# A change to a kernel

A Trainium2 kernel in raw Bass. Each change is traced through the code before it is run; then its result is given, and at the end why.

## The inputs

From the reference program:

~~~python
kernel_name = 'mk_decoder_postln_d1_seqx_r2_33f22c'
~~~

The reference program's inputs, by name, type and shape:

~~~text
x: float32 [8, 100, 512]
ctx_1024: float32 [8, 722, 512]
L0_attn_key: float32 [1024, 4, 512]
L0_attn_value: float32 [1024, 4, 512]
L0_attn_u_w: float32 [1024, 512]
L0_attn_u_b: float32 [1024]
L0_attn_v_w: float32 [1024, 512]
L0_attn_v_b: float32 [1024]
L0_attn_o_w: float32 [512, 1024]
L0_attn_o_b: float32 [512]
L0_attn_pos: float32 [8, 1023]
L0_attn_zero: float32 [8, 1]
L0_attn_neg: float32 [8, 1023]
L0_xattn_Wq: float32 [512, 512]
L0_xattn_bq: float32 [512]
L0_xattn_Wk: float32 [512, 512]
L0_xattn_bk: float32 [512]
L0_xattn_Wv: float32 [512, 512]
L0_xattn_bv: float32 [512]
L0_xattn_Wo: float32 [512, 512]
L0_xattn_bo: float32 [512]
L0_ffn_W1: float32 [8, 2048, 512]
L0_ffn_W2: float32 [8, 512, 2048]
L0_ffn_Wr: float32 [8, 512]
~~~

## The kernel

This version passes the check below. Parts that the changes do not touch are left out, as marked.

~~~python
from collections import namedtuple
import numpy as np
import concourse.bass as bass
from concourse import mybir
F32 = mybir.dt.float32
F32R = mybir.dt.float32r
I32 = mybir.dt.int32
ALU = mybir.AluOpType
ACT = mybir.ActivationFunctionType
AX = mybir.AxisListType.X
P = 128
N, L, D = 8, 100, 512
T = N * L
HT = T // 2
KD = D // P
TILES = -(-T // P)
FULL = T // P
LAST = T - FULL * P
F1 = 2 * D
MH = F1 // P
BS = P // N
AH, AD = 16, 32
HB = AH * L // 2
G4 = AH // 4
E, DFF = 8, 2048
CAPS = (240, 240, 240, 240, 240, 184, 152, 128)
CMAX = CAPS[0]
CT = -(-CMAX // P)
CE = CAPS[1]
LATE = (2, 5, 3, 6, 4, 7)
FINAL = len(LATE) - 1
CF = CAPS[LATE[FINAL]]
MAX_OVER = 7
POS1 = MAX_OVER + 1
STEPS_OVER = -(-(T - min(CAPS)) // CE)
LATE_ROW = [(POS1 + 1) * CE + sum(CAPS[s] for s in LATE[:n]) for n in range(len(LATE))]
ROW_F = LATE_ROW[FINAL]
ROW_L = LATE_ROW[FINAL - 1]
CL = CAPS[LATE[FINAL - 1]]
OFF = [0, POS1 * CE] + [LATE_ROW[LATE.index(s)] for s in range(2, E)]
assert POS1 * CE % P == 0
ROWS = -(-(ROW_F + CF) // P) * P
# ... lines 43 to 48 stand in the diff
FIRST_RANKED = TILES - 2
WO_FROM = 3
WARM = 8
WARM_LAST = 5
WARM_RANK = 9
WARM_SLOT = 3
WARM_ROWS = 12
WARM_FILL = 8
WARM_DRAIN = 4
WARM_TURNED = 4
WARM_SPLIT = 3
SHARE_IN = 2
HELD = (1, 3)
SHORT = (3,)
OUT_BANK = (5, 6, 7, 0, 1, 2, 3)
ON_POOL = (0, 2, 4)
MASKED = -1e30
V0, U0, U1, V1, O0, O1, WK, CTX0, CTX1, WQ, WV, WO = range(12)
FIRST = 12
ORDER = [(1, 0), (1, 1), (2, 0), (1, 2), (2, 1), (1, 3), (2, 2), (2, 3)]
PER = len(ORDER)
EXTRA = 2
FIRST_LOOP = FIRST + PER - 1
TURN = [(1, 0), (2, 3), (1, 1), (2, 0), (1, 2), (2, 1), (1, 3), (2, 2)]
LATE_PIECES = len(LATE) * PER + 1
assert FIRST % RING == 0 and PER % RING == 0
Late = namedtuple("Late", "n")
def rows(t):
    return min(P, T - t * P)
def decoder_layer(nc, x_tok, x_feat, pieces, ffn_pieces, u_b, v_b, o_b, mix_taps, bq, bk, bv_bo,
                  router_w, out):
    routed = nc.dram_tensor("routed", (ROWS, D), F32, kind="Internal").ap()
    expert_out = nc.dram_tensor("expert_out", (ROW_L + 1, D), F32, kind="Internal").ap()
    late_out = nc.dram_tensor("late_out", (CL + 1, D), F32, kind="Internal").ap()
    top = [-(-nc.sbuf_base // 64) * 64]
    def sb(name, shape, dt=F32, offset=None):
        if offset is None:
            offset = top[0]
            top[0] += -(-int(np.prod(shape[1:])) * 4 // 32) * 32
        return nc.alloc_sbuf_tensor_at(name, list(shape), dt, offset=offset)
    FEAT = KD * T * 4
    raw = [sb(f"raw{i}", [P, 2048]) for i in range(RING)]
    whi = [sb(f"whi{i}", [P, 2048], F32R) for i in range(RING)]
    wlo = [sb(f"wlo{i}", [P, 2048], F32R) for i in range(RING)]
    region_a = top[0]
    xf_hi = sb("xf_hi", [P, KD, T], F32R)
    xf_lo = sb("xf_lo", [P, KD, T], F32R)
    region_b = top[0]
    gated0_hi = sb("gated0_hi", [P, KD, T], F32R)
    gated0_lo = sb("gated0_lo", [P, KD, T], F32R)
    region_c = top[0]
    u_feat = sb("u_feat", [P, KD, T])
    v_tok = sb("v_tok", [P, TILES, 512])
    x = sb("x", [P, TILES, D])
    gated1_hi = sb("gated1_hi", [P, KD, T], F32R, region_a)
    gated1_lo = sb("gated1_lo", [P, KD, T], F32R, region_a + FEAT)
    k_feat = sb("k_feat", [P, KD, T], F32, region_a)
    q_feat = sb("q_feat", [P, KD, T], F32, region_a + FEAT)
    x2_feat = sb("x2_feat", [P, KD, T], F32, region_a)
    squares = sb("squares", [P, TILES, D], F32, region_b)
    diag = sb("diag", [P, T], F32, region_b + TILES * D * 4)
    probs = sb("probs", [L, 2, AH * L], F32, region_b)
    probs_t = sb("probs_t", [L, 2, 2, HB], F32, region_b + 2 * AH * L * 4)
    x_f = sb("x_f", [P, KD, T], F32, region_c)
    x1_hi = sb("x1_hi", [P, KD, T], F32R, region_c)
    x1_lo = sb("x1_lo", [P, KD, T], F32R, region_c + FEAT)
    att_hi = sb("att_hi", [P, KD, T], F32R, region_c)
    att_lo = sb("att_lo", [P, KD, T], F32R, region_c + FEAT)
    moe_top = [region_a]
    def sb_moe(name, shape, dt=F32):
        o = moe_top[0]
        moe_top[0] += int(np.prod(shape[1:])) * 4
        assert moe_top[0] <= region_c
        return sb(name, shape, dt, o)
    xg = sb_moe("xg", [P, CT, D])
    xg_cat = sb_moe("xg_cat", [P, KD, 2, CMAX], F32R)
    hidden = sb_moe("hidden", [P, 2, 4, CMAX])
    h_cat = sb_moe("h_cat", [P, 2, 2, 4, CMAX], F32R)
    h_hi, h_lo = h_cat[:, 0], h_cat[:, 1]
    cross = sb_moe("cross", [P, 2, 2, CMAX])
# ... lines 129 to 131 left out
    pick_buf = [sb_moe(f"pick{i}", [P, D]) for i in range(4)]
# ... lines 133 to 147 left out
    before = sb("before", [P, P])
# ... lines 149 to 174 left out
    less_mean = sb("less_mean", [P, TILES])
# ... lines 176 to 242 left out
    pick_buf += [sb_router(f"pick{i}", [P, D]) for i in range(4, NPICK)]
# ... lines 244 to 288 left out
    share_done, final_read, final_split, add_mm = (sem(s) for s in
                                                   ("share_done", "final_read", "final_split", "add_mm"))
# ... lines 291 to 294 left out
    mean3, ssq_done, std3, rstd3_done, out_done = (sem(s) for s in
                                                   ("mean3", "ssq_done", "std3", "rstd3_done", "out_done"))
# ... lines 297 to 368 left out
    with nc.Block() as block:
# ... lines 370 to 463 left out
        def _(pool):
# ... lines 465 to 551 left out
            for i, (t, c) in enumerate(PICKS):
# ... lines 553 to 557 left out
                if i >= NPICK:
                    pool.wait_ge(share_done, i - NPICK + 1)
                pool.indirect_dma_start(
                    out=pick_buf[i % NPICK][0:rows(t), :], out_offset=None, in_=late_out if c == 2 else expert_out,
                    in_offset=bass.IndirectOffsetOnAxis(ap=(from1, from2, from_l)[c][0:rows(t), t:t + 1], axis=0))\
                    .then_inc(pick_in[i % NPICK], 16)
            for t in ON_POOL:
                a = x[0:rows(t), t, :]
                pool.wait_ge(rstd3_done, t + 1)
                pool.tensor_scalar(a, a, less_mean[0:rows(t), t:t + 1], rstd3[0:rows(t), t:t + 1], ALU.add, ALU.mult)\
                    .then_inc(out_ready_pool, 1)
        @block.scalar
        def _(act):
# ... lines 571 to 582 left out
            def u_silu(g, n):
# ... lines 584 to 586 left out
                act.activation(a, a, ACT.Silu, bias=ub_col[:, 4 * g + j:4 * g + j + 1]).then_inc(u_act, 1)
# ... lines 588 to 599 left out
            for t in range(TILES):
                r = rows(t)
                act.activation(squares[0:r, t, :], x[0:r, t, :], ACT.Square, accum_out=scale_col[0:r, t:t + 1])\
# ... lines 603 to 635 left out
            for t in range(TILES):
                r = rows(t)
                act.wait_ge(var1, t + 1)
                act.activation(std[0:r, t % 2:t % 2 + 1], mv[0:r, t % 2, 1:2], ACT.Sqrt,
                               bias=eps_col[0:r, :]).then_inc(std1, 1)
            split_hi(CTX1)
            def kq(i):
# ... lines 643 to 649 left out
                act.activation(to, frm, ACT.Identity, bias=(bq_col if c else bk_col)[:, j:j + 1])\
# ... lines 651 to 708 left out
            def normalise(t, factors, done):
                r, b = rows(t), t % 2
                act.wait_ge(factors, t + 1)
                act.activation(x[0:r, t, :], x[0:r, t, :], ACT.Identity, bias=shift[0:r, b:b + 1],
# ... lines 713 to 715 left out
            for t in range(TILES):
                r = rows(t)
                act.wait_ge(var2, t + 1)
                act.activation(std[0:r, t % 2:t % 2 + 1], mv[0:r, t % 2, 1:2], ACT.Sqrt,
                               bias=eps_col[0:r, :]).then_inc(std2, 1)
# ... lines 721 to 800 left out
                hidden_silu(g, q, 0)
                cross_half(g, q, 1)
                if turn:
                    xg_halves(after(g))
                hidden_silu(g, q, 1)
            def short_units(g, q, turn=False):
                c = cap(g)
                cross_half(g, q, 0)
                cross_half(g, q, 1)
                if turn:
                    xg_halves(after(g))
                hidden_silu(g, q, 0)
                hidden_silu(g, q, 1)
                act.wait_ge(*counted(h_act, g, 8, 2 * q + 2, blocks))
                act.wait_ge(*counted(g2_mm, g, 4, q - 1, blocks))
                act.activation(h_hi[:, q % 2, :, 0:c], hidden[:, q % 2, :, 0:c], ACT.Copy)\
                   .then_inc(signal(h_split_hi, g), 1)
            def share_out():
                act.wait_ge(share_mm, 1)
                act.activation(share_t[0:CF, :], bank[0:CF, 6:8, :].rearrange("p b c -> p (b c)")[:, 0:T], ACT.Copy)\
                   .then_inc(share_out_done, 1)
            def block_of(g, share=False):
                hi_ahead(g, 0)
                units(g, 0)
                if not is_first(g):
                    hi_ahead(g, 1)
                    results_behind(g)
                hi_ahead(g, 2)
                units(g, 1)
                if held(g, 1):
                    results_turned(g)
                hi_ahead(g, 3)
                if share:
                    share_out()
                hi_ahead(g, 4)
                units(g, 2)
                hi_ahead(g, 5)
                if held(g):
                    cross_half(g, 3, 0)
                    hi_ahead(g, 6)
                    hidden_silu(g, 3, 0)
                    cross_half(g, 3, 1)
                    xg_halves(after(g))
                    hidden_silu(g, 3, 1)
                else:
                    hi_ahead(g, 6)
                    units(g, 3, turn=True)
                hi_ahead(g, 7)
            def short_block(g, final=False):
                hi_ahead(g, 0)
                short_units(g, 0)
                hi_ahead(g, 1)
                results_behind(g)
                hi_ahead(g, 2)
                short_units(g, 1)
                hi_ahead(g, 3)
                hi_ahead(g, 4)
                short_units(g, 2)
                hi_ahead(g, 5)
                short_units(g, 3, turn=not final)
                if not final:
                    hi_ahead(g, 6)
                    hi_ahead(g, 7)
            xg_halves(0)
            stream_hi(FIRST + 2)
            block_of(0)
            act.wait_ge(filled, POS1 * CE // P * 16 + 16)
            blocks = act.value_load(n_over_blocks[0:1, 0:1], min_val=0, max_val=MAX_OVER) + 2
            with act.Fori(1, blocks) as g:
                block_of(g)
            for n in range(FINAL):
                if n in SHORT:
                    short_block(Late(n))
                else:
                    block_of(Late(n), n == SHARE_IN)
            short_block(Late(FINAL), final=True)
            act.activation(std3_col[:, 0:1], eps_col[:], ACT.Sqrt)
            act.wait_ge(y_out[1], rows_out(FINAL))
            act.wait_ge(final_mm, 1)
            act.activation(final_hi[0:CF, :], bank[0:CF, 4, :], ACT.Copy).then_inc(final_read, 1)
# ... lines 881 to 887 stand in the diff
                               bias=eps_col[0:r, :]).then_inc(std3, 1)
        @block.vector
        def _(dve):
            steps = [0]
            def link(ins):
                steps[0] += 1
                ins.then_inc(dve_step, 1)
                dve.wait_ge(dve_step, steps[0])
            def f(ap):
                return ap.bitcast(F32)
            def split_lo(i):
                dve.wait_ge(w_hi, i + 1)
                dve.tensor_tensor(wlo[i % RING][:], raw[i % RING][:], f(whi[i % RING][:]), ALU.subtract)\
                   .then_inc(w_lo, 1)
            def x_lo(c):
                ks, cols = X_PARTS[c]
                dve.wait_ge(xf_hi_done, c + 1)
                dve.tensor_tensor(xf_lo[:, ks, cols], x_f[:, ks, cols], f(xf_hi[:, ks, cols]), ALU.subtract)\
                   .then_inc(xf_lo_done, 1)
            def v_scale(g, t):
                r = rows(t)
                dve.wait_ge(v_mm, TILES * g + t + 1)
                if g and t == 0:
                    dve.wait_ge(y_mm, 4)
                dve.scalar_tensor_tensor(v_tok[0:r, t, :], bank[0:r, v_bank(g, t), :],
                                         scale_col[0:r, t:t + 1], v_bias[0:r, g * 512:(g + 1) * 512],
                                         ALU.mult, ALU.add).then_inc(v_biased, 1)
            def u_scale(g, n):
                j, hf = n // 2, n % 2
                cols = slice(hf * HT, (hf + 1) * HT)
                dve.wait_ge(u_mm, 8 * g + n + 1)
                if g:
                    dve.wait_ge(y_lo, j + 1)
                dve.tensor_tensor(u_feat[:, j, cols], bank[:, n % 4, 0:HT], scale_row[:, cols], ALU.mult)\
                   .then_inc(u_scaled, 1)
            def gate(g, j):
                hi, lo = (gated1_hi, gated1_lo) if g else (gated0_hi, gated0_lo)
                a = 6 if j % 2 == 0 else 4
                dve.wait_ge(y_mm, 4 * g + j + 1)
                dve.wait_ge(u_act, 8 * g + 2 * j + 2)
                for b_, c0 in ((a, 0), (a + 1, 512)):
                    u = u_feat[:, j, c0:min(c0 + 512, T)]
                    ins = dve.tensor_tensor(u, bank[:, b_, 0:u.shape[1]], u, ALU.mult)
                ins.then_inc(y_gated, 1)
                dve.wait_ge(y_hi, 4 * g + j + 1)
                dve.tensor_tensor(lo[:, j, :], u_feat[:, j, :], f(hi[:, j, :]), ALU.subtract).then_inc(y_lo, 1)
            for k in range(KD):
                x_lo(k)
                dve.wait_ge(*((v0_hi, k + 1) if k < KD - 1 else (w_hi, 1)))
                dve.tensor_tensor(wlo[0][:, V0_PART[k]], raw[0][:, V0_PART[k]], f(whi[0][:, V0_PART[k]]), ALU.subtract)\
                   .then_inc(v0_lo if k < KD - 1 else w_lo, 1)
            x_lo(KD)
            x_lo(KD + 1)
            dve.wait_ge(rms_done, 1)
            link(dve.tensor_scalar(scale_col[:], scale_col[:], 1e-8, None, ALU.add))
            link(dve.reciprocal(scale_col[:], scale_col[:]))
            dve.wait_ge(consts, 15)
            for t in range(TILES):
                r = rows(t)
                ins = dve.tensor_scalar(diag[:, t * P:t * P + r], ident[:, 0:r], scale_col[:, t:t + 1], None, ALU.mult)
            ins.then_inc(diag_done, 1)
            dve.wait_ge(small_in, 96)
            v_scale(0, 0)
            v_scale(0, 4)
            split_lo(U0)
            for t in V_ORDER[2:]:
                v_scale(0, t)
            split_lo(U1)
            dve.wait_ge(scale_row_done, 2)
            u_scale(0, 0)
            u_scale(0, 1)
            dve.tensor_copy(ones_r[:], ones[:])
            dve.tensor_copy(before_r[:], before[:])
            link(dve.tensor_reduce(same_b[:], ident[:].rearrange("p (b i) -> p b i", i=N), AX, ALU.add))
            dve.tensor_tensor(mix[:].rearrange("p h (b i) -> p h b i", i=N),
                              bc(taps[:].rearrange("p (h i) -> p h i", i=N).unsqueeze(2), [P, MH, BS, N]),
                              bc(same_b[:].unsqueeze(1).unsqueeze(3), [P, MH, BS, N]), ALU.mult)\
                .then_inc(mix_done, 1)
            u_scale(0, 2)
            split_lo(V1)
# ... lines 968 to 1256 left out
            def add_shares(i0, i1):
                for i in range(i0, i1):
                    t, c = PICKS[i]
                    r = rows(t)
                    dve.wait_ge(pick_in[i % NPICK], 16 * (i // NPICK + 1))
                    if c:
                        dve.wait_ge(share_done, i)
                    dve.scalar_tensor_tensor(x[0:r, t, :], pick_buf[i % NPICK][0:r, :],
                                             (gate1, gate2, gate_l)[c][0:r, t:t + 1],
                                             x[0:r, t, :], ALU.mult, ALU.add).then_inc(share_done, 1)
# ... lines 1267 to 1299 left out
                    lo_ahead(g, 5)
                    hidden_sum(g, 3, 1)
                    xg_halves(after(g))
                    hidden_halves(g, 3)
                    lo_ahead(g, 6)
                else:
                    lo_ahead(g, 5)
                    lo_ahead(g, 6)
                    units(g, 3, turn=True)
                lo_ahead(g, 7)
            def short_sums(g, q):
                hidden_sum(g, q, 0)
                hidden_sum(g, q, 1)
            def short_low(g, q):
                half, c = q % 2, cap(g)
                dve.wait_ge(*counted(h_split_hi, g, 4, q + 1, blocks))
                dve.tensor_tensor(h_lo[:, half, :, 0:c], hidden[:, half, :, 0:c], f(h_hi[:, half, :, 0:c]),
                                  ALU.subtract).then_inc(signal(h_split, g), 1)
            def short_block(g):
                lo_ahead(g, 0)
                short_sums(g, 0)
                short_low(g, 0)
                lo_ahead(g, 1)
                short_sums(g, 1)
                lo_ahead(g, 2)
                short_low(g, 1)
                lo_ahead(g, 3)
                short_sums(g, 2)
                lo_ahead(g, 4)
                short_low(g, 2)
                hidden_sum(g, 3, 0)
                lo_ahead(g, 5)
                hidden_sum(g, 3, 1)
                xg_halves(after(g))
                short_low(g, 3)
                lo_ahead(g, 6)
                lo_ahead(g, 7)
            def gathering_block(g):
                lo_ahead(g, 0)
                units(g, 0)
                lo_ahead(g, 1)
                if held(g, 1):
                    results_summed(g)
                lo_ahead(g, 2)
                units(g, 1)
                lo_ahead(g, 3)
                lo_ahead(g, 4)
                hidden_sum(g, 2, 0)
                add_shares(0, 1)
                hidden_sum(g, 2, 1)
                add_shares(1, 2)
                hidden_halves(g, 2)
                lo_ahead(g, 5)
                lo_ahead(g, 6)
                hidden_sum(g, 3, 0)
                add_shares(2, 3)
                hidden_sum(g, 3, 1)
                xg_halves(after(g))
                hidden_halves(g, 3)
                lo_ahead(g, 7)
                add_shares(3, 5)
            def final_block(g):
                lo_ahead(g, 0)
                add_shares(5, 6)
                short_sums(g, 0)
                add_shares(6, 8)
                short_low(g, 0)
                lo_ahead(g, 1)
                add_shares(8, 10)
                short_sums(g, 1)
                lo_ahead(g, 2)
                short_low(g, 1)
                add_shares(10, 12)
                lo_ahead(g, 3)
                add_shares(12, 14)
                short_sums(g, 2)
                lo_ahead(g, 4)
                short_low(g, 2)
                lo_ahead(g, 5)
                add_shares(14, 16)
# ... lines 1380 to 1390 stand in the diff
            block_of(0, where_final)
            blocks = dve.value_load(n_over_blocks[0:1, 0:1], min_val=0, max_val=MAX_OVER) + 2
            with dve.Fori(1, blocks) as g:
                block_of(g)
            for n in range(FINAL):
                if n in SHORT:
                    short_block(Late(n))
                elif n == FINAL - 1:
                    gathering_block(Late(n))
                else:
                    block_of(Late(n), {0: final_holders, 1: where_late}.get(n))
            final_block(Late(FINAL))
            def step(ins):
                steps[0] += 1
                ins.then_inc(dve_step, 1)
# ... lines 1406 to 1411 stand in the diff
            def mean_taken(t, added):
                r = rows(t)
                dve.wait_ge(dve_step, added)
                dve.tensor_scalar(less_mean[0:r, t:t + 1], sum3[0:r, t:t + 1], -1.0 / D, None, ALU.mult).then_inc(mean3, 1)
            def inverted(t):
                r = rows(t)
                dve.wait_ge(std3, t + 1)
                dve.reciprocal(rstd3[0:r, t:t + 1], std3_col[0:r, t:t + 1]).then_inc(rstd3_done, 1)
            def written(t):
                if t in ON_POOL:
                    return
                a = x[0:rows(t), t, :]
                dve.wait_ge(rstd3_done, t + 1)
                dve.tensor_scalar(a, a, less_mean[0:rows(t), t:t + 1], rstd3[0:rows(t), t:t + 1], ALU.add, ALU.mult)\
                   .then_inc(out_ready, 1)
            for t in range(TILES):
                added = added_final(t)
                if t >= 2:
                    inverted(t - 2)
                mean_taken(t, added)
                if t >= 2:
                    written(t - 2)
            for t in range(TILES - 2, TILES):
                inverted(t)
                written(t)
        @block.tensor
        def _(pe):
            def wh(i, sub=512):
                return (whi[i % RING][:, 0:KD * sub].rearrange("p (k n) -> p k n", k=KD),
                        wlo[i % RING][:, 0:KD * sub].rearrange("p (k n) -> p k n", k=KD))
            def mm3(o, a, b, first, last):
                pe.matmul(o, a[0], b[0], start=first, stop=False)
                pe.matmul(o, a[0], b[1], start=False, stop=False)
                return pe.matmul(o, a[1], b[0], start=False, stop=last)
            xf = (xf_hi, xf_lo)
            def v_tile(g, t):
                r = rows(t)
                if g:
                    pe.wait_ge(v_biased, TILES + max(t - 3, 0))
                if g and t == 0:
                    pe.wait_ge(y_gated, 4)
                w = wh(V1 if g else V0)
                for k in range(KD):
                    mm = mm3(bank[0:r, v_bank(g, t), :], [a[:, k, t * P:t * P + r] for a in xf],
                             [a[:, k, :] for a in w], k == 0, k == KD - 1)
                mm.then_inc(v_mm, 1)
            def u_half(g, n):
                j, hf = n // 2, n % 2
                if 8 * g + n >= 4:
                    pe.wait_ge(u_scaled, 8 * g + n - 3)
                w = wh(U1 if g else U0)
                for k in range(KD):
                    mm = mm3(bank[:, n % 4, 0:HT], [a[:, k, j * P:(j + 1) * P] for a in w],
                             [a[:, k, hf * HT:(hf + 1) * HT] for a in xf], k == 0, k == KD - 1)
                mm.then_inc(u_mm, 1)
            def mix_head(g, j):
                idx = 4 * g + j
                if idx >= 2:
                    pe.wait_ge(y_gated, idx - 1)
                a = 6 if j % 2 == 0 else 4
                for t in range(TILES):
                    r = rows(t)
                    mm = pe.matmul(bank[:, a + t // 4, (t % 4) * P:(t % 4) * P + r],
                                   v_tok[0:r, t, j * P:(j + 1) * P], mix[0:r, 4 * g + j, 0:r],
                                   start=True, stop=True)
                mm.then_inc(y_mm, 1)
            gated = [(gated0_hi, gated0_lo), (gated1_hi, gated1_lo)]
            def project(t, half):
                r = rows(t)
                if half == 0 and t >= 4:
                    pe.wait_ge(r1_done, t - 3)
                w = wh(O1 if half else O0)
                for k in range(KD):
                    mm = mm3(bank[0:r, t % 4, :], [a[:, k, t * P:t * P + r] for a in gated[half]],
                             [a[:, k, :] for a in w], half == 0 and k == 0, half == 1 and k == KD - 1)
                if half:
                    mm.then_inc(o_mm, 1)
            def keep_warm(b, n):
                for _ in range(n):
                    pe.matmul(bank[:, b, 0:P], ones[:], ones[:], start=True, stop=True)
# ... lines 1492 to 1911 left out
~~~

## The check

Each version is built for the chip and then run in the instruction-level simulator with its race detector on. The run must end, and the outputs must be finite and agree with the reference within bounds. A version can fail by a data race, a semaphore race, a deadlock, NaN or inf, wrong values, a read of memory that it has not written, or a refusal by the build. The simulator fills memory that was never written with NaN and refuses most reads of bytes that still belong to an earlier tile.

## Change 1, to the kernel above

~~~diff
--- before.py
+++ after.py
@@ -43,6 +43,7 @@
 assert CF <= P
 AHEAD = 3
 NPICK = 9
+LATE_FROM = 4
 RING = 4
 EPS = 1e-5
 TIE = 1e-37
@@ -881,7 +882,7 @@
             for t in range(TILES):
                 r = rows(t)
                 act.wait_ge(mean3, t + 1)
-                act.activation(pick_buf[t][0:r, :], x[0:r, t, :], ACT.Square, bias=less_mean[0:r, t:t + 1],
+                act.activation(pick_buf[3 + t % 6][0:r, :], x[0:r, t, :], ACT.Square, bias=less_mean[0:r, t:t + 1],
                                accum_out=ssq3[0:r, t:t + 1]).then_inc(ssq_done, 1)
                 act.wait_ge(ssq_done, t + 1)
                 act.activation(std3_col[0:r, t:t + 1], ssq3[0:r, t:t + 1], ACT.Sqrt, scale=1.0 / D,
@@ -1380,11 +1381,10 @@
                 short_sums(g, 3)
                 add_shares(16, 17)
                 short_low(g, 3)
-                add_shares(17, 20)
+                add_shares(17, TILES * 2 + LATE_FROM)
                 dve.wait_ge(final_read, 1)
                 dve.tensor_tensor(final_lo[0:CF, :], bank[0:CF, 4, :], f(final_hi[0:CF, :]), ALU.subtract)\
                    .then_inc(final_split, 1)
-                add_shares(20, 21)
             first_low(1)
             dve.wait_ge(w_lo, FIRST + 2)
             stream_lo(FIRST + 2)
@@ -1406,6 +1406,9 @@
                 return steps[0]
             def added_final(t):
                 r = rows(t)
+                if t >= LATE_FROM:
+                    add_shares(2 * TILES + t, 2 * TILES + t + 1)
+                    dve.wait_ge(share_done, 2 * TILES + t + 1)
                 dve.wait_ge(add_mm, t + 1)
                 return step(dve.scalar_tensor_tensor(x[0:r, t, :], bank[0:r, OUT_BANK[t], :], gate_f[0:r, t:t + 1],
                                                      x[0:r, t, :], ALU.mult, ALU.add, accum_out=sum3[0:r, t:t + 1]))
~~~

### Trace

1. The diff, hunk by hunk.
 - Hunk 1 adds the constant `LATE_FROM = 4`.
 - Hunk 2 moves the scratch output of the ACT Square from `pick_buf[t]` to `pick_buf[3 + t % 6]`.
 - Hunk 3 changes `add_shares(17, 20)` to `add_shares(17, TILES * 2 + LATE_FROM)` and drops `add_shares(20, 21)` from `final_block`.
 - Hunk 4 makes `added_final(t)`, for t >= 4, run one share, number 2*TILES + t, and wait on `share_done`.

2. Constants: T = 800, so TILES = 7. The first range is now 17 to 18, so only pick 17 stays in `final_block`. `added_final` runs picks 18, 19 and 20 at t = 4, 5, 6. All 21 picks are still consumed once and in rising order, so `share_done` still ends at 21.

3. Does pick 14+t belong to tile t? The definition of PICKS is left out. The old total of 21 = 3*7, and `late_out if c == 2`, fit a last group (0,2) to (6,2). If so, pick 18 updates x tile 4, just before `added_final(4)` reads it. The printed lines show nothing against that order.

4. Where do the late picks lie? Slots go by `i % NPICK` with NPICK = 9: pick 18 is in slot 0, 19 in slot 1, 20 in slot 2. These are now read while ACT is already squaring tiles. ACT writes slots 3, 4, 5, 6, 7, 8, 3 for t = 0..6. No slot among 0, 1, 2 is written, so the deferred reads and the scratch are disjoint. With the old `pick_buf[t]`, t = 0 would have overwritten slot 0; the moved index removes that.

5. Are slots 3..8 free when ACT writes them? Their last gathers are picks 12..17 (12 % 9 = 3, 17 % 9 = 8). DVE waits `pick_in` before each use, so those gathers have landed. The last reader is pick 17. ACT's t = 0 waits `mean3` >= 1, incremented by `mean_taken(0)`, which waits `dve_step` for `added_final(0)`, issued after pick 17 on the same queue. The Trainium skill's PSUM page states that VectorE's queue is strict FIFO. Slot 8 is first rewritten at t = 5, after `mean3` >= 6; by then pick 18, which waits `share_done` >= 18, has itself confirmed pick 17. Slot 3, written at t = 0, was read by pick 12, confirmed by pick 13's or a later pick's wait `share_done` >= i. Slot 3 is reused at t = 6 by ACT alone, after its own `ssq_done` wait.

6. Read after write on x. The Trainium skill's VectorE page warns that program order does not make a same-engine read safe. For t >= 4 the new `dve.wait_ge(share_done, 2 * TILES + t + 1)` demands 19, 20, 21, each reached only when that share has completed. For t = 3, pick 17 is not waited for directly, but `mean_taken(0)` to `mean_taken(2)` wait for later DVE steps before `added_final(3)` reads tile 3. Tiles 0..2 were confirmed by pick 17's own wait `share_done` >= 17.

7. Can the waits stall? Pick 18's gather on Pool needs `share_done` >= 10, pick 20's needs 12; both are met in `final_block`. Pool issues every gather before its `rstd3_done` waits. `pick_in[0]` must reach 16 * 3 = 48 for pick 18, its third use. ACT's `final_read` comes before its tile loop and needs `y_out[1]` and `final_mm`. The printed waits put no late share before them; any PE wait on `share_done` is in left-out lines.

8. Moving the shares past `final_split`: `final_lo` reads bank 4 and `final_hi` after `final_read`, touching neither x nor the picks. `added_final` still waits `add_mm` before its `OUT_BANK` read, so no PSUM access is new. `share_done` has one incrementing engine, and each share is fully waited for before the next, so no foreign increment can meet its waits.

9. Other readers of x tiles 4..6: ACT Square waits `mean3` >= t+1, after the share and the sum. Pool's tile 4 waits `rstd3_done` >= 5, later still. `written(t-2)` touches a different tile.

10. Operands: slots 7 and 8 are `[P, D]` F32 like the old ones, so Square's output is legal. No space is added; `add_shares` is defined in the same DVE function.

11. Weighing: no fault is found. The riskiest new access is DVE's late read of slots 0..2 beside ACT's scratch writes, closed by `pick_buf[3 + t % 6]`. The remaining risk is the unseen PICKS order and PE waits. The forecast is a pass.

Verdict before the run: it passes the check (chance of passing: 88 in 100).

### Result

The version passed the check. It also gave the right result on a Trainium2 chip.

## Why change 1 passed

A near version failed with a data race:

~~~text
RaceCondition: Single-core race (core 0)
WRITE(pick0_90) without proper synchronization with prior op WRITE(pick0_90) that updates pick_in0 to 48, but this WRITE only waited on pick_in0 >= 32. The prior op is SDMA packets on SWDGE queue 0 (qPoolDynamic) engines 0,1,2,3,4,5,6,7,8,9,10,11,12,13,14,15 (#45 on engine 0).
Prior Instruction I-1265 :  PL DMACopy out=[dt.float32@pick0_90_set:[[512, 128], [1, 512]]] in=[dt.float32@late_out_set:[[512, 241], [1, 512]], dt.int32@from_l_149_set+4:[[7, 128], [1, 1]], R[Pool_last_index_1263]] queue=qPoolDynamic mode=Copy oob_is_err=True cce_op=AluOpType.bypass single_packet=False ant_dge_precooked=False  update:S[pick_in0]+=16
[cut]
~~~

From that version to this one:

~~~diff
--- before.py
+++ after.py
@@ -883,5 +883,5 @@
                 r = rows(t)
                 act.wait_ge(mean3, t + 1)
-                act.activation(pick_buf[t][0:r, :], x[0:r, t, :], ACT.Square, bias=less_mean[0:r, t:t + 1],
+                act.activation(pick_buf[3 + t % 6][0:r, :], x[0:r, t, :], ACT.Square, bias=less_mean[0:r, t:t + 1],
                                accum_out=ssq3[0:r, t:t + 1]).then_inc(ssq_done, 1)
                 act.wait_ge(ssq_done, t + 1)
~~~

Slots are `i % NPICK` with `NPICK = 9`, so the three shares moved into DVE's tile loop, which runs beside ACT's, picks 18, 19 and 20, sit in slots 0, 1 and 2. ACT squares tile 0 after `act.wait_ge(mean3, t + 1)`. That orders it behind `added_final(0)` on DVE, and so behind pick 17, but not behind picks 18 to 20, which DVE takes only at t = 4, 5, 6.

The deciding line is `pick_buf[3 + t % 6]`: it writes slots 3, 4, 5, 6, 7, 8, 3 and never 0 to 2. The last gathers into slots 3 to 8 are picks 12 to 17, and DVE has consumed all of them before `mean3` reaches 1.

The near version kept `pick_buf[t]`. Its message names two writes of `pick0_90`: the gather I-1265 from `late_out_set`, which brings `pick_in0` to 48 (the third use, pick 18), and a write that had seen only 32 (pick 9, the second use). The second write is likely ACT's Square for t = 0. In the kernel before the change, `add_shares(20, 21)` ended inside `final_block`, so all the gathers had been waited for before `mean3` rose, and `pick_buf[t]` was safe. The rule, that an engine's write to a reused slot must be ordered after the completion of the last DMA into it, here by a wait reaching that DMA's full count, comes from the message, and the Trainium skill's DMA page supports it.

The trace in hindsight. The forecast was right. Step 4 decided it: slots 0, 1, 2 against 3, 4, 5, 6, 7, 8, 3, with the failure of `pick_buf[t]` at slot 0 foreseen. Step 5 closed the remaining slots.

Step 8 is false in "each share is fully waited for before the next": `if c:` skips the `share_done` wait when c is 0. The late picks are waited for by the new `dve.wait_ge(share_done, 2 * TILES + t + 1)`, at 19, 20, 21.

Step 3 guessed PICKS from the total of 21. The message's `from_l_149_set+4` with row step 7 fits pick 18 as tile 4. Step 7 left PE waits in left-out lines open; the pass shows that the run ends. Step 8 also took `final_lo` as apart from x and the picks, though its placement is left out.

To carry over. When the consumers of DMA-filled slots are moved past another engine's reuse of those buffers as scratch, list the slots still in flight by `i % NPICK` and check that the scratch index misses each one, or that a wait covers its last gather and the consumer's read of it.
